# A change to a kernel

A Trainium2 kernel in raw Bass. Each change is traced through the code before it is run; then its result is given, and at the end why.

## The inputs

The reference program's inputs, by name, type and shape:

~~~text
L0_attn_x: float32 [1, 1024, 256]
L0_attn_w_qkv: float32 [256, 768]
L0_attn_w_g: float32 [256, 256]
L0_attn_w_proj: float32 [256, 256]
L0_attn_gn_weight: float32 [256]
L0_attn_gn_bias: float32 [256]
L0_ffn_gate_w: float32 [256, 768]
L0_ffn_up_w: float32 [256, 768]
L0_ffn_down_w: float32 [768, 256]
L0_ffn_gate_scale: float32 [768]
L0_ffn_up_scale: float32 [768]
L0_ffn_down_scale: float32 [256]
~~~

## The kernel

This version passes the check below. Parts that the changes do not touch are left out, as marked.

~~~python
from contextlib import ExitStack
import numpy as np
import concourse.bass as bass
from concourse import mybir
F32, F32R, F16, U32 = mybir.dt.float32, mybir.dt.float32r, mybir.dt.float16, mybir.dt.uint32
ALU = mybir.AluOpType
ACT = mybir.ActivationFunctionType
AX = mybir.AxisListType
P = 128
T, C, I = 1024, 256, 768
H, D = 16, 16
NT = T // P
KC = C // P
NI = I // P
TH = 4
GT = TH * P
NG = NT // TH
HG = 4
EPS = 1e-5
EXP_BITS, HALF_BIT = 0x7F800000, 0x00400000
LIFT = 2.0 ** 20
GRID_MIN = 1.5 * 2.0 ** -6 * LIFT
W_SCALE = 1.125 * 2.0 ** 119
H_SCALE = 2.0 ** -90
F_SCALE = 2.0 ** -60
GRID_SLOTS = 4
CUTS = [0, 128, 384, 512, 768]
PIECES = [(m, a, b) for a, b in zip(CUTS, CUTS[1:]) for m in ("gate", "up")] + [("down", 0, 3), ("down", 3, 6)]
PRODUCTS = ([(g, i) for g in range(NG) for i in range(3)] + [(g, 3) for g in range(NG)]
            + [(g, i) for g in range(NG) for i in range(4, NI)]
            + [(g, i) for g in range(NG, 2 * NG) for i in range(NI)])
PIECES_NEEDED = [2, 4, 4, 6, 8, 8]
REST_ON_POOL = [0, 1, 2, 6, 8, 11]
FUSE_SLOTS = 4
SG_SLOTS = 4
WARM_UP = 5
def rests(n):
    on_pool = sum(j < n for j in REST_ON_POOL)
    return n - on_pool, on_pool
# ... lines 40 to 47 left out
    scale = dim_scale[None, :] ** (pos[:, None] / f(512.0))
# ... lines 49 to 63 left out
def macaron(nc, x, w_qkv, w_g, w_proj, gn_w, gn_b, gate_w, up_w, down_w, gate_s, up_s, down_s,
            rotation_t, mask_t, out):
    with ExitStack() as ctx:
        def sb(name, shape, dt=F32):
            return ctx.enter_context(nc.sbuf_tensor(name, shape, dt))
        def sem(name):
            return ctx.enter_context(nc.semaphore(name))
# ... lines 71 to 73 left out
        grid = sb("grid", [P, GRID_SLOTS, KC * 384])
# ... lines 75 to 119 left out
        raws = {m: raw[:, i * KC * I:(i + 1) * KC * I] for i, m in enumerate(("gate", "up", "down"))}
# ... lines 121 to 125 left out
        v_own = [v2[:, b].rearrange("p (a e) w -> p a (e w)", e=2).rearrange("p a (u w) -> p a u w", w=D)[:, :, 0::3]
                 for b in range(2)]
        def piece(base, q):
            m, a, b = PIECES[q]
            if m == "down":
                return base[:, a * C:b * C].rearrange("p (k n) -> p k n", k=b - a)
            return base.rearrange("p (k n) -> p k n", k=KC)[:, :, a:b]
        def packed(ring, q):
            m, a, b = PIECES[q]
            k, n = (b - a, C) if m == "down" else (KC, b - a)
            return ring[:, q % GRID_SLOTS, 0:k * n].rearrange("p (k n) -> p k n", k=k)
        bank = [ctx.enter_context(nc.psum_tensor(f"bank{i}", [P, 512], F32)) for i in range(8)]
# ... lines 138 to 144 left out
        b_gn = [bank[7]] * (NT - 2) + [bank[6], bank[0]]
        x_in = [sem(f"x_in{n}") for n in range(3)]
        mask_in, rows_in, ds_in = sem("mask_in"), sem("rows_in"), sem("ds_in")
        raw_in = [sem(f"raw_in{q}") for q in range(len(PIECES))]
        wqkv_in, wg_in, wp_in, early_in, late_in, stored = (
            sem(n) for n in ("wqkv_in", "wg_in", "wp_in", "early_in", "late_in", "stored"))
        lifted, exp_done, added, sub_done, w_ready = (
            sem(n) for n in ("lifted", "exp_done", "added", "sub_done", "w_ready"))
        shift_done, h_act = sem("shift_done"), sem("h_act")
        vec_turned, vec_done, ds_done, const_done, v_zero = (
            sem(n) for n in ("vec_turned", "vec_done", "ds_done", "const_done", "v_zero"))
        stats_done, aggr_done, ve_done, rstd_done, h_done, turned = (
            sem(n) for n in ("stats_done", "aggr_done", "ve_done", "rstd_done", "h_done", "turned"))
        hhi_done, hlo_done, gate_done, up_done, silu_done, fuse_done, fhi_done, flo_dve = (
# ... lines 159 to 179 left out
        def _(sp):
            x_dram = x.rearrange("b (g t p) c -> (b g) p t c", g=NG, p=P)
            out_dram = out.rearrange("b (t p) c -> (b t) p c", p=P)
            w_dram = {"gate": gate_w.rearrange("(k p) n -> p k n", p=P), "up": up_w.rearrange("(k p) n -> p k n", p=P),
                      "down": down_w.rearrange("(k p) n -> p k n", p=P)}
            def load_piece(q):
                m, a, b = PIECES[q]
                src = w_dram[m][:, a:b, :] if m == "down" else w_dram[m][:, :, a:b]
                sp.dma_start(piece(raws[m], q), src).then_inc(raw_in[q], 16)
            load_piece(0)
            sp.dma_start(xt[:, 0:2, :], x_dram[0][:, 0:2, :]).then_inc(x_in[0], 16)
            sp.dma_start(xt[:, 2:TH, :], x_dram[0][:, 2:TH, :]).then_inc(x_in[1], 16)
            load_piece(1)
            load_piece(2)
            load_piece(3)
            sp.dma_start(msk[:, :], mask_t).then_inc(mask_in, 16)
            for src, at, n in ((gate_s, 0, NI), (up_s, NI, NI), (gn_w, 2 * NI, KC), (gn_b, 2 * NI + KC, KC)):
                sp.dma_start(rows[at:at + n, :], src.rearrange("(i p) -> i p", p=P)).then_inc(rows_in, 16)
            sp.dma_start(xt[:, TH:NT, :], x_dram[1]).then_inc(x_in[2], 16)
            for q in range(4, len(PIECES)):
                load_piece(q)
            sp.dma_start(ds[:, :], down_s.partition_broadcast(P)).then_inc(ds_in, 16)
            sp.dma_start(wqkv[:, :, :], w_qkv.rearrange("(k p) n -> p k n", p=P)).then_inc(wqkv_in, 16)
            sp.dma_start(wg[:, :, :], w_g.rearrange("(k p) n -> p k n", p=P)).then_inc(wg_in, 16)
            sp.dma_start(wp[:, :, :], w_proj.rearrange("(k p) n -> p k n", p=P)).then_inc(wp_in, 16)
            table = rotation_t.rearrange("(t p) c -> p t c", p=P)
            sp.wait_ge(sub_done, len(PIECES) - 2)
            sp.dma_start(rotation[:, 0:early, :], table[:, 0:early, :]).then_inc(early_in, 16)
            sp.wait_ge(sub_done, len(PIECES))
            sp.dma_start(rotation[:, early:NT, :], table[:, early:NT, :]).then_inc(late_in, 16)
            for t in range(NT):
                sp.wait_ge(out_done, t + 1)
                sp.dma_start(out_dram[t], xt[:, t, :]).then_inc(stored, 16)
            sp.wait_ge(stored, 16 * NT)
        @block.gpsimd
        def _(pool):
            def roots(i):
                a, b = root_groups[i]
                pool.wait_ge(aggr_done, b)
                pool.tensor_scalar(ve[:, a:b], mv[:, a:b, 1], EPS, None, ALU.add).then_inc(ve_done, 1)
                pool.wait_ge(ve_done, i + 1)
                pool.tensor_tensor(rstd[:, a:b], ve[:, a:b], neg_half[:, 0:b - a], ALU.pow).then_inc(rstd_done, 1)
            def rest_f(j):
                pool.wait_ge(fhi_done, j + 1)
                g, i = PRODUCTS[j]
                pool.tensor_tensor(flo[:, g % NG, i, :], fuse[:, j % FUSE_SLOTS, :], fhi[:, g % NG, i, :].bitcast(F32),
                                   ALU.subtract).then_inc(flo_pool, 1)
            def add_down(t):
                pool.wait_ge(yd_done, t + 1)
                pool.tensor_tensor(x1[:, t, :], yd[:, t % 2, :], xt[:, t, :], ALU.add).then_inc(x1_done, 1)
            def group_roots(c):
                pool.wait_ge(gvar_done, c + 1)
                if c >= 1:
                    pool.wait_ge(grstd_done, c)
                pool.tensor_scalar(gve[:, :], gvar[:, :], 1.0 / D, EPS, ALU.mult, ALU.add).then_inc(gve_done, 1)
                pool.wait_ge(gve_done, c + 1)
                if c >= 2:
                    pool.wait_ge(gn_done, c - 1)
                pool.tensor_tensor(grstd[:, c % 2], gve[:, :], neg_half[:, :], ALU.pow).then_inc(grstd_done, 1)
            def add_state(c):
                pool.wait_ge(kvm_done, c + 1)
                if c >= 2:
                    pool.wait_ge(state_done, c - 1)
                    pool.wait_ge(gn_done, c - 1)
                pool.wait_ge(y_half, KC * c)
                pool.tensor_tensor(state[:, (c + 1) % 2], state[:, c % 2], kvm[:, :, :], ALU.add).then_inc(state_done, 1)
            pool.memset(neg_half[:, :], -0.5).then_inc(const_done, 1)
            pool.memset(v2[:, :, :, :], 0.0).then_inc(v_zero, 1)
            pool.wait_ge(const_done, 1)
            roots(0)
            roots(1)
            for n in range(0, 3):
                rest_f(n)
            rest_f(6)
            rest_f(8)
            add_down(0)
            add_down(1)
            roots(2)
            rest_f(11)
            add_down(2)
# ... lines 260 to 276 left out
            group_roots(NT - 2)
            group_roots(NT - 1)
            roots(NG + NT + 2)
            roots(NG + NT + 3)
        @block.scalar
        def _(act):
            def lift(q):
                act.wait_ge(raw_in[q], 16)
                if q >= GRID_SLOTS:
                    act.wait_ge(w_ready, q - GRID_SLOTS + 1)
                nc.scalar.activation(packed(grid, q), piece(raws[PIECES[q][0]], q), ACT.Copy,
                                     scale=LIFT).then_inc(lifted, 1)
            def to_weights(q):
                act.wait_ge(sub_done, q + 1)
                nc.scalar.activation(piece(wr[PIECES[q][0]][:, :], q), packed(grid, q), ACT.Copy,
                                     scale=-W_SCALE).then_inc(w_ready, 1)
            def norm_act(n):
                act.wait_ge(shift_done, n // TH + 1)
                if n >= TH:
                    act.wait_ge(turned, n - TH + 1)
                nc.scalar.activation(h[:, n % TH, :], xt[:, n, :], ACT.Identity, scale=rstd[:, n:n + 1],
                                     bias=shift[:, n:n + 1]).then_inc(h_act, 1)
            def split_h(g, k):
                act.wait_ge(turned, (g if g < NG else g + NG) * TH + TH)
                if g >= NG:
                    act.wait_ge(up_done, NG * NI)
                nc.scalar.activation(hhi[:, k, g % NG, :], turn[g][k][:, :], ACT.Copy, scale=H_SCALE).then_inc(hhi_done, 1)
            def silu(j):
                if j == 0:
                    act.wait_ge(vec_done, 3)
                act.wait_ge(gate_done, j + 1)
                if j >= 2:
                    act.wait_ge(fuse_done, j - 1)
                i = PRODUCTS[j][1]
                nc.scalar.activation(gact[:, j % 2, :], pairs[j // (NG * NI)][j % 2][0][:, :], ACT.Silu,
                                     scale=gate_col[:, i:i + 1]).then_inc(silu_done, 1)
            def split_f(j):
                act.wait_ge(fuse_done, j + 1)
                if j >= NG * NI:
                    act.wait_ge(down_done, NT)
                g, i = PRODUCTS[j]
                nc.scalar.activation(fhi[:, g % NG, i, :], fuse[:, j % FUSE_SLOTS, :], ACT.Copy).then_inc(fhi_done, 1)
            def copy_h2(c):
                act.wait_ge(turned, NT + c + 1)
# ... lines 321 to 323 left out
                nc.scalar.activation(h2[:, c % 2, :, :], b_turn[:, 0:C].rearrange("p (k t) -> p k t", k=KC),
                                     ACT.Copy).then_inc(h2_done, 1)
            def copy_v(c):
                act.wait_ge(vg_done, c + 1)
# ... lines 328 to 332 left out
                nc.scalar.activation(v_own[c % 2], b_vg[:, 0:C].rearrange("p (a e w) -> p a e w", e=2, w=D),
                                     ACT.Copy).then_inc(v_done, 1)
                if c >= SG_SLOTS:
                    act.wait_ge(go_done, c - SG_SLOTS + 1)
                nc.scalar.activation(sg[:, c % SG_SLOTS, :, :], b_vg[:, C:2 * C].rearrange("p (k t) -> p k t", k=KC),
                                     ACT.Silu).then_inc(sg_done, 1)
            def copy_qk(c):
# ... lines 340 to 347 left out
                if c >= 1:
                    act.wait_ge(y_half, KC * c)
                nc.scalar.activation(qT[:, :, :], q_src, ACT.Copy).then_inc(qT_copied, 1)
            def copy_y(c):
                act.wait_ge(y_half, KC * (c + 1))
                if c >= 2:
                    act.wait_ge(y_turned, c - 1)
                nc.scalar.activation(yT[:, c % 2, :, :], b_y.rearrange("p (k t) -> p k t", k=KC),
                                     ACT.Copy).then_inc(yT_done, 1)
            def square(c):
                act.wait_ge(gd_done, c + 1)
# ... lines 359 to 365 left out
                for k in range(KC):
                    last = nc.scalar.activation(ga[:, k, :], b_gn[c][:, C + k * P:C + (k + 1) * P], ACT.Identity,
                                                scale=gnw_col[:, k:k + 1], bias=gnb_col[:, k:k + 1])
                last.then_inc(ga_done, 1)
            act.wait_ge(const_done, 1)
            nc.scalar.activation(warm[:, :], neg_half[:, 0:1], ACT.Silu)
            lift(0)
            to_weights(0)
            lift(1)
            lift(2)
            norm_act(0)
            norm_act(2)
            to_weights(1)
            lift(3)
            split_h(0, 0)
            split_h(0, 1)
            to_weights(2)
            lift(4)
            to_weights(3)
            silu(0)
            lift(5)
            lift(6)
            norm_act(4)
            norm_act(6)
            silu(1)
            lift(7)
            split_h(1, 0)
            split_h(1, 1)
            to_weights(4)
            silu(2)
            split_f(0)
            split_f(1)
            to_weights(5)
            silu(3)
            lift(8)
            split_f(2)
            silu(4)
            to_weights(6)
            split_f(3)
            silu(5)
            lift(9)
            to_weights(7)
            split_f(4)
            silu(6)
            split_f(5)
            silu(7)
            split_f(6)
            to_weights(8)
            silu(8)
            split_f(7)
            split_f(8)
            silu(9)
            to_weights(9)
            silu(10)
            split_f(9)
            split_f(10)
            silu(11)
            split_f(11)
            copy_h2(0)
# ... lines 425 to 463 left out
                if j > j0 + NI:
                    split_f(j - 1)
            split_f(j0 + 2 * NI - 1)
        @block.vector
        def _(dve):
            def grid_step(q):
                dve.wait_ge(lifted, q + 1)
                dve.tensor_scalar(packed(grid, q).bitcast(U32), packed(grid, q).bitcast(U32),
                                  EXP_BITS, HALF_BIT, ALU.bitwise_and, ALU.bitwise_or).then_inc(exp_done, 1)
            def grid_add(q):
                dve.wait_ge(exp_done, q + 1)
                w = piece(raws[PIECES[q][0]], q)
                dve.scalar_tensor_tensor(out=w, in0=packed(grid, q), scalar=GRID_MIN, in1=w,
                                         op0=ALU.max, op1=ALU.add).then_inc(added, 1)
            def grid_sub(q):
                dve.wait_ge(added, q + 1)
                dve.scalar_tensor_tensor(out=packed(grid, q), in0=packed(grid, q), scalar=GRID_MIN,
                                         in1=piece(raws[PIECES[q][0]], q),
                                         op0=ALU.max, op1=ALU.subtract).then_inc(sub_done, 1)
            def shift_rows(g):
                a, b = root_groups[g]
                dve.wait_ge(rstd_done, g + 1)
                dve.scalar_tensor_tensor(out=shift[:, a:b], in0=mv[:, a:b, 0], scalar=-1.0, in1=rstd[:, a:b],
                                         op0=ALU.mult, op1=ALU.mult).then_inc(shift_done, 1)
            def tile_stats(n):
                if n < NT:
                    dve.wait_ge(x_in[min(n // 2, 2)], 16)
                elif n < 2 * NT:
                    dve.wait_ge(x1_done, n - NT + 1)
                else:
                    dve.wait_ge(x2_done, n - 2 * NT + 1)
                src = xt if n < NT else x1
                dve.bn_stats(stats[:, n, :], src[:, n % NT, :]).then_inc(stats_done, 1)
            def mean_var(n):
                dve.wait_ge(stats_done, n + 1)
                dve.bn_aggr(mv[:, n, :], stats[:, n, :]).then_inc(aggr_done, 1)
            def norm_stats(a, b):
                for n in range(a, b):
                    tile_stats(n)
                for n in range(a, b):
                    mean_var(n)
            def turned_vectors():
                dve.wait_ge(vec_turned, 1)
                dve.tensor_scalar(vec[:, 0:NI], bank[7][:, 0:NI], 1.0 / (W_SCALE * H_SCALE), None,
                                  ALU.mult).then_inc(vec_done, 1)
                dve.tensor_scalar(vec[:, NI:2 * NI], bank[7][:, NI:2 * NI], F_SCALE / (W_SCALE * H_SCALE), None,
                                  ALU.mult).then_inc(vec_done, 1)
                dve.tensor_copy(vec[:, 2 * NI:], bank[7][:, 2 * NI:2 * NI + 2 * KC]).then_inc(vec_done, 1)
            def half_scale():
                dve.wait_ge(ds_in, 16)
                dve.tensor_scalar(ds[:, :], ds[:, :], 0.5 / (W_SCALE * F_SCALE), None, ALU.mult).then_inc(ds_done, 1)
            def norm_tile(n):
                dve.wait_ge(rstd_done, roots_until(n))
                if n >= TH:
                    dve.wait_ge(turned, n - TH + 1)
                src = xt if n < NT else x1
                dve.tensor_scalar(h[:, n % TH, :], src[:, n % NT, :], mv[:, n, 0:1], rstd[:, n:n + 1],
                                  ALU.subtract, ALU.mult).then_inc(h_done, 1)
            def norm(a, b):
                for n in range(a, b):
                    norm_tile(n)
            def rest_h(g, k):
                dve.wait_ge(hhi_done, KC * g + k + 1)
                if g >= NG:
                    dve.wait_ge(up_done, NG * NI)
                dve.scalar_tensor_tensor(out=hlo[:, k, g % NG, :], in0=turn[g][k][:, :], scalar=H_SCALE,
                                         in1=hhi[:, k, g % NG, :].bitcast(F32), op0=ALU.mult,
                                         op1=ALU.subtract).then_inc(hlo_done, 1)
            def fuse_up(j):
                dve.wait_ge(up_done, j + 1)
                dve.wait_ge(silu_done, j + 1)
                if j == 0:
                    dve.wait_ge(vec_done, 3)
                last = j - FUSE_SLOTS
                if last >= 0:
                    if last in REST_ON_POOL:
                        dve.wait_ge(flo_pool, rests(last + 1)[1])
                    else:
                        dve.wait_ge(flo_dve, rests(last + 1)[0])
                i = PRODUCTS[j][1]
                dve.scalar_tensor_tensor(out=fuse[:, j % FUSE_SLOTS, :], in0=pairs[j // (NG * NI)][j % 2][1][:, :], scalar=up_col[:, i:i + 1],
                                         in1=gact[:, j % 2, :], op0=ALU.mult, op1=ALU.mult).then_inc(fuse_done, 1)
            def rest_f(j):
                dve.wait_ge(fhi_done, j + 1)
                if j >= NG * NI:
                    dve.wait_ge(down_done, NT)
                g, i = PRODUCTS[j]
                dve.tensor_tensor(flo[:, g % NG, i, :], fuse[:, j % FUSE_SLOTS, :], fhi[:, g % NG, i, :].bitcast(F32),
                                  ALU.subtract).then_inc(flo_dve, 1)
            def scale_down(d):
                dve.wait_ge(down_done, d + 1)
                if d == 0:
                    dve.wait_ge(ds_done, 1)
                if 2 <= d < NT + 2:
                    dve.wait_ge(x1_done, min(d - 1, NT))
                dve.tensor_tensor(yd[:, d % 2, :], downs[d][:, 0:C], ds[:, :], ALU.mult).then_inc(yd_done, 1)
            def add_down(d):
                dve.wait_ge(yd_done, d + 1)
                dve.tensor_tensor(xt[:, d - NT, :], yd[:, d % 2, :], x1[:, d - NT, :], ALU.add).then_inc(out_done, 1)
# ... lines 563 to 574 left out
            def rotate(c):
# ... lines 576 to 583 left out
                dve.tensor_tensor(ro[:, :, 1], rc2[:, :, 1], rs2[:, :, 0], ALU.add).then_inc(rot_done, 1)
            def mask_scores(c, r):
                dve.wait_ge(sc_done, c + 1)
                if c >= 1:
                    dve.wait_ge(y_half, KC * c)
                dve.tensor_tensor(sc[:, r].rearrange("p k m t -> p (k m) t"),
                                  b_sc[r][:, :].rearrange("p (g t) -> p g t", t=P),
                                  causal.unsqueeze(1).to_broadcast([P, 2 * KC, P]), ALU.mult).then_inc(sc_masked, 1)
            def mask_kv(c):
                dve.wait_ge(kv_done, c + 1)
                if c >= 2:
                    dve.wait_ge(state_done, c - 1)
                dst = kvm[:, :, :] if c else state[:, 1]
                dve.tensor_tensor(dst, b_kv.rearrange("p (k d) -> p k d", k=KC),
                                  own.unsqueeze(1).to_broadcast([P, KC, P]), ALU.mult).then_inc(kvm_done, 1)
            def per_head(t):
                return t.rearrange("p (h d) -> p h d", h=H)
            def group_mean(c):
                dve.wait_ge(y_turned, c + 1)
                if c >= 1:
                    dve.wait_ge(gd_done, c)
                dve.tensor_reduce(gsum[:, :], per_head(b_turned_y[c][:, 0:C]), AX.X, ALU.add).then_inc(gsum_done, 1)
                dve.wait_ge(gsum_done, c + 1)
                if c >= 2:
                    dve.wait_ge(gn_done, c - 1)
                dve.scalar_tensor_tensor(out=per_head(gd[:, c % 2]), in0=gsum[:, :].unsqueeze(2).to_broadcast([P, H, D]),
                                         scalar=-1.0 / D, in1=per_head(b_turned_y[c][:, 0:C]),
                                         op0=ALU.mult, op1=ALU.add).then_inc(gd_done, 1)
            def group_var(c):
                dve.wait_ge(gsq_done, c + 1)
                if c >= 1:
                    dve.wait_ge(gve_done, c)
                dve.tensor_reduce(gvar[:, :], per_head(gsq[:, :]), AX.X, ALU.add).then_inc(gvar_done, 1)
            def group_norm(c):
                dve.wait_ge(grstd_done, c + 1)
                if c >= 1:
                    dve.wait_ge(gn_turned, c)
                dve.tensor_tensor(per_head(gn[:, :]), per_head(gd[:, c % 2]),
                                  grstd[:, c % 2].unsqueeze(2).to_broadcast([P, H, D]), ALU.mult).then_inc(gn_done, 1)
            def gated(c):
                dve.wait_ge(ga_done, c + 1)
                dve.wait_ge(sg_done, c + 1)
                if c >= 1:
                    dve.wait_ge(proj_done, c)
                dve.tensor_tensor(go[:, :, :], ga[:, :, :], sg[:, c % SG_SLOTS, :, :], ALU.mult).then_inc(go_done, 1)
            def add_proj(c):
                dve.wait_ge(proj_done, c + 1)
                dve.tensor_tensor(x1[:, c, :], b_gn[c][:, C:2 * C], x1[:, c, :], ALU.add).then_inc(x2_done, 1)
            grid_step(0)
            grid_add(0)
            grid_sub(0)
            tile_stats(0)
            tile_stats(1)
            mean_var(0)
            tile_stats(2)
            mean_var(1)
            tile_stats(3)
            mean_var(2)
            mean_var(3)
            grid_step(1)
            grid_add(1)
            grid_sub(1)
            shift_rows(0)
            norm_tile(1)
            norm_tile(3)
            grid_step(2)
            grid_add(2)
            turned_vectors()
            rest_h(0, 0)
            rest_h(0, 1)
            grid_sub(2)
            grid_step(3)
            grid_add(3)
            grid_sub(3)
            for n in range(4, 8):
                tile_stats(n)
            for n in range(4, 8):
                mean_var(n)
            fuse_up(0)
            grid_step(4)
            grid_add(4)
            grid_sub(4)
            shift_rows(1)
            norm_tile(5)
            norm_tile(7)
            fuse_up(1)
            rest_h(1, 0)
            rest_h(1, 1)
            grid_step(5)
            grid_add(5)
            grid_sub(5)
            fuse_up(2)
            grid_step(6)
            grid_add(6)
            grid_sub(6)
            fuse_up(3)
            grid_step(7)
            grid_add(7)
            fuse_up(4)
            grid_sub(7)
            half_scale()
            fuse_up(5)
            grid_step(8)
            rest_f(3)
            fuse_up(6)
            grid_add(8)
            rest_f(4)
            fuse_up(7)
            grid_sub(8)
            rest_f(5)
            fuse_up(8)
            grid_step(9)
            grid_add(9)
            grid_sub(9)
            rest_f(7)
            fuse_up(9)
            fuse_up(10)
            rest_f(9)
            scale_down(0)
            rest_f(10)
# ... lines 704 to 718 left out
            scale_down(5)
            scale_down(6)
            norm_tile(NT + 2)
            scale_down(7)
            for c in range(NT - 1):
                if c >= 2:
                    group_mean(c - 2)
                    group_var(c - 2)
                rotate_parts(c + 1)
                mask_kv(c)
                mask_scores(c, 0)
                mask_scores(c, 1)
                if c >= 3:
                    add_proj(c - 3)
                if c == NT - 2:
                    norm_stats(2 * NT + TH - 1, 2 * NT + TH)
                if c >= 2:
                    group_norm(c - 2)
                mask_scores(c, 2)
                mask_scores(c, 3)
                if c == NT - 2:
                    norm(2 * NT, 2 * NT + TH - 1)
                rotate(c + 1)
                if c + 3 < NT:
                    norm_stats(NT + c + 3, NT + c + 4)
                elif c == NT - 3:
                    norm_stats(2 * NT, 2 * NT + TH - 1)
                else:
                    norm_tile(2 * NT + TH - 1)
                if c >= 2:
                    gated(c - 2)
                if c + 3 < NT:
                    norm(NT + c + 3, NT + c + 4)
            c, j0 = NT - 1, NG * NI
            group_mean(c - 2)
            group_var(c - 2)
            group_mean(c - 1)
            mask_scores(c, 0)
            mask_scores(c, 1)
            group_var(c - 1)
            add_proj(c - 3)
            mask_scores(c, 2)
            mask_scores(c, 3)
            rest_h(2, 0)
            group_norm(c - 2)
            rest_h(2, 1)
            group_mean(c)
            gated(c - 2)
            group_norm(c - 1)
            group_var(c)
            fuse_up(j0)
            gated(c - 1)
            add_proj(c - 2)
            rest_f(j0)
            fuse_up(j0 + 1)
            norm_stats(2 * NT + TH, 2 * NT + TH + 1)
            group_norm(c)
            add_proj(c - 1)
            norm_stats(2 * NT + TH + 1, 2 * NT + TH + 2)
            gated(c)
            rest_f(j0 + 1)
            fuse_up(j0 + 2)
            add_proj(c)
            norm_stats(3 * NT - 2, 3 * NT)
            norm(2 * NT + TH, 3 * NT - 2)
            fuse_up(j0 + 3)
            rest_f(j0 + 2)
            norm(3 * NT - 2, 3 * NT)
            rest_f(j0 + 3)
            fuse_up(j0 + 4)
            rest_f(j0 + 4)
            fuse_up(j0 + 5)
            rest_h(3, 0)
            rest_h(3, 1)
            rest_f(j0 + 5)
            for i in range(NI):
                fuse_up(j0 + NI + i)
                if i:
                    rest_f(j0 + NI + i - 1)
                if i in (0, 1):
# ... lines 799 to 807 left out
        def _(pe):
            def keep_busy(n):
                for _ in range(n):
                    pe.matmul(bank[6][:, 0:C], zeros[:, 0:P], zeros[:, 0:C], start=True, stop=True)
            def turn_h(g):
                n0 = (g if g < NG else g + NG) * TH
                if g == 1:
                    pe.wait_ge(hlo_done, KC)
                if g == 2:
                    pe.wait_ge(rs_done, NT)
                    pe.wait_ge(sg_done, NT)
                if g == 3:
                    pe.wait_ge(gd_done, NT)
                    pe.wait_ge(x2_done, NT - 1)
                for t in range(TH):
                    if g < NG and t % 2 == 0:
                        pe.wait_ge(h_act, g * TH // 2 + t // 2 + 1)
                    else:
                        pe.wait_ge(h_done, normed_until(n0 + t))
                    for k in range(KC):
                        mm = pe.transpose(turn[g][k][:, t * P:(t + 1) * P], h[:, (n0 + t) % TH, k * P:(k + 1) * P], ident)
                    mm.then_inc(turned, 1)
            def first_gate_up():
                pe.wait_ge(hhi_done, KC)
                for half in (hhi, hlo):
                    if half is hlo:
                        pe.wait_ge(hlo_done, KC)
                    for m in ("gate", "up"):
                        pe.wait_ge(w_ready, 1 if m == "gate" else PIECES_NEEDED[0])
                        for k in range(KC):
                            mm = pe.matmul(pairs[0][0][m == "up"][:, :], wr[m][:, k * I:k * I + P], half[:, k, 0, :],
# ... lines 839 to 841 left out
            def gate_up(j, parts=("gate", "up")):
                g, i = PRODUCTS[j]
                if g < NG:
                    pe.wait_ge(w_ready, PIECES_NEEDED[i])
                if i == 0:
                    pe.wait_ge(hhi_done, KC * (g + 1))
                if j >= 2:
                    pe.wait_ge(silu_done, j - 1)
                    pe.wait_ge(fuse_done, j - 1)
                if j == NG * NI:
                    pe.wait_ge(hlo_done, KC * (NG + 1))
                elif j == NG * NI + 1:
                    pe.wait_ge(sc_masked, HG * NT)
                for m in parts:
                    dst = pairs[g // NG][j % 2][m == "up"]
                    for half in (hhi, hlo):
                        if half is hlo:
                            pe.wait_ge(hlo_done, KC * (g + 1))
                        for k in range(KC):
                            mm = pe.matmul(dst[:, :], wr[m][:, k * I + i * P:k * I + (i + 1) * P], half[:, k, g % NG, :],
                                           start=(k == 0 and half is hhi), stop=(k == KC - 1 and half is hlo))
                    mm.then_inc(gate_done if m == "gate" else up_done, 1)
            def down(d, first=0, last=NI):
                g, t = divmod(d, TH)
                n = products_until(g, last - 1)
                pe.wait_ge(flo_dve, rests(n)[0])
                pe.wait_ge(flo_pool, rests(n)[1])
                if d == 0:
                    pe.wait_ge(w_ready, len(PIECES) - 1 if last <= NI // 2 else len(PIECES))
                if first == 0:
                    if d == 1:
                        pe.wait_ge(vec_done, 3)
                    elif 2 <= d < NT or NT + 2 <= d < NT + 6:
                        pe.wait_ge(yd_done, d - 1)
                    elif d == NT:
                        pe.wait_ge(gd_done, NT - 1)
                        pe.wait_ge(x2_done, NT - 2)
                    elif d == NT + 1:
                        pe.wait_ge(x2_done, NT)
                    elif d >= NT + 6:
                        pe.wait_ge(hlo_done, 2 * NG * KC)
                for i in range(first, last):
                    for half in (fhi, flo):
                        mm = pe.matmul(downs[d][:, 0:C], half[:, g % NG, i, t * P:(t + 1) * P],
                                       wr["down"][:, i * C:(i + 1) * C],
                                       start=(i == 0 and half is fhi), stop=(i == NI - 1 and half is flo))
                if last == NI:
                    mm.then_inc(down_done, 1)
# ... lines 890 to 924 left out
            def turn_qk(c):
                pe.wait_ge(rot_done, 2 * (c + 1))
                if c == 0:
                    pe.wait_ge(fuse_done, NG * NI)
                else:
                    pe.wait_ge(sc_masked, HG * (c - 1) + 1)
                for a in range(2 * KC):
                    mm = pe.transpose(b_qkT[:, a * P:(a + 1) * P], rot[:, c % 2, a * P:(a + 1) * P], ident)
                mm.then_inc(qk_turned, 1)
# ... lines 934 to 948 left out
            def values(c, k):
                if k == 0:
                    pe.wait_ge(v_done, c + 1)
                    if c < NT - 1:
                        pe.wait_ge(kvm_done, c + 1)
                    if c >= 1:
                        pe.wait_ge(yT_done, c)
                        pe.wait_ge(qT_copied, c + 1)
                    if c >= 2:
                        pe.wait_ge(state_done, c - 1)
                if c >= 1:
                    pe.matmul(b_y[:, k * P:(k + 1) * P], state[:, c % 2, k, :], qT[:, k, :], start=True, stop=False,
                              skip_group_check=True)
                for r in range(HG):
                    pe.wait_ge(sc_masked, c * HG + r + 1)
                    for m in range(2):
                        hd = (k * HG + r) * 2 + m
                        mm = pe.matmul(b_y[r * 2 * D:(r + 1) * 2 * D, k * P:(k + 1) * P], v2[:, c % 2, hd, :],
                                       sc[:, r, k, m, :], start=(c == 0 and m == 0), stop=(m == 1), skip_group_check=True)
                mm.then_inc(y_half, 1)
# ... lines 969 to 980 left out
            def turn_y(c):
# ... lines 982 to 984 left out
                elif c == NT - 1:
                    pe.wait_ge(sc_masked, HG * NT)
                elif c == NT - 2:
                    pe.wait_ge(gd_done, c)
# ... lines 989 to 997 left out
            def turn_gn(c):
                pe.wait_ge(gn_done, c + 1)
                if c == NT - 1:
                    pe.wait_ge(yT_done, NT)
                elif c == NT - 2:
                    pe.wait_ge(sc_masked, HG * NT)
                elif c >= 1:
                    pe.wait_ge(x2_done, c)
                pe.wait_ge(gd_done, NT - 1 if c >= NT - 3 else c + 1)
                for k in range(KC):
                    mm = pe.transpose(b_gn[c][:, C + k * P:C + (k + 1) * P], gn[:, k * P:(k + 1) * P], ident)
                mm.then_inc(gn_turned, 1)
            def project_out(c):
                pe.wait_ge(go_done, c + 1)
                if c == 0:
                    pe.wait_ge(wp_in, 16)
                pe.wait_ge(gd_done, NT - 1 if c >= NT - 4 else c + 2)
                pe.wait_ge(ga_done, c + 1)
                for k in range(KC):
# ... lines 1017 to 1022 left out
            pe.wait_ge(mask_in, 16)
            pe.wait_ge(rows_in, 16 * 4)
            pe.transpose(bank[7][:, 0:2 * NI + 2 * KC], rows[:, :], ident[0:2 * NI + 2 * KC, 0:2 * NI + 2 * KC]).then_inc(vec_turned, 1)
            turn_h(0)
            keep_busy(1)
            first_gate_up()
            keep_busy(4)
            gate_up(1)
            gate_up(2)
            keep_busy(1)
            turn_h(1)
            keep_busy(1)
            for j in range(3, 9):
                gate_up(j)
            down(0, 0, NI // 2)
            down(1, 0, NI // 2)
            gate_up(9)
            gate_up(10)
# ... lines 1041 to 1058 left out
            for c in range(NT - 1):
                scores(c)
                if c >= 3:
                    project_out(c - 3)
                project_vg(c + 1)
                if c + 2 < NT:
                    turn_h2(c + 2)
                if c >= 2:
                    turn_gn(c - 2)
                values(c, 0)
                values(c, 1)
                if c >= 1:
                    turn_y(c - 1)
                turn_qk(c + 1)
                if c + 2 < NT:
                    project_qk(c + 2)
                if c + 1 < NT - 1:
                    update_state(c + 1)
            c, j0 = NT - 1, NG * NI
            turn_h(2)
# ... lines 1079 to 1100 left out
            down(NT + 1)
            gate_up(j0 + NI + 1)
            down(NT + 2)
            down(NT + 3)
            for j in range(j0 + NI + 2, j0 + 2 * NI):
                gate_up(j)
            d = NT + TH
            down(d, 0, NI - 2)
            for d in range(NT + TH + 1, 2 * NT):
                down(d, 0, NI - 2)
                down(d - 1, NI - 2)
            down(2 * NT - 1, NI - 2)
_INS = ["L0_attn_x", "L0_attn_w_qkv", "L0_attn_w_g", "L0_attn_w_proj", "L0_attn_gn_weight", "L0_attn_gn_bias",
        "L0_ffn_gate_w", "L0_ffn_up_w", "L0_ffn_down_w", "L0_ffn_gate_scale", "L0_ffn_up_scale", "L0_ffn_down_scale"]
def kernel(**inputs):
    import concourse.bacc as bacc
    from concourse.bass_utils import run_bass_kernel_spmd
    nc = bacc.Bacc("TRN2", target_bir_lowering=False, num_devices=1)
# ... lines 1119 to 1121 left out
    for name, a in given.items():
        arrays[f"in_{name}"] = a
        args.append(nc.dram_tensor(f"in_{name}", a.shape, mybir.dt.from_np(a.dtype), kind="ExternalInput").ap())
    out = nc.dram_tensor("out", (1, T, C), F32, kind="ExternalOutput").ap()
# ... lines 1126 to 1129 left out
~~~

## The check

Each version is built for the chip and then run in the instruction-level simulator with its race detector on. The run must end, and the outputs must be finite and agree with the reference within bounds. A version can fail by a data race, a semaphore race, a deadlock, NaN or inf, wrong values, a read of memory that it has not written, or a refusal by the build. The simulator fills memory that was never written with NaN and refuses most reads of bytes that still belong to an earlier tile.

## Change 1, to the kernel above

~~~diff
--- before.py
+++ after.py
@@ -19,17 +19,20 @@
 EPS = 1e-5
 EXP_BITS, HALF_BIT = 0x7F800000, 0x00400000
 LIFT = 2.0 ** 20
-GRID_MIN = 1.5 * 2.0 ** -6 * LIFT
+GRID_MIN = 1.5 * 2.0 ** -6
 W_SCALE = 1.125 * 2.0 ** 119
 H_SCALE = 2.0 ** -90
 F_SCALE = 2.0 ** -60
-GRID_SLOTS = 4
-CUTS = [0, 128, 384, 512, 768]
+GRID_SLOTS = 3
+CUTS = [0, 128, 384, 768]
 PIECES = [(m, a, b) for a, b in zip(CUTS, CUTS[1:]) for m in ("gate", "up")] + [("down", 0, 3), ("down", 3, 6)]
-PRODUCTS = ([(g, i) for g in range(NG) for i in range(3)] + [(g, 3) for g in range(NG)]
-            + [(g, i) for g in range(NG) for i in range(4, NI)]
+SUB_ON_POOL = [0, 2, 4, 6]
+def subs(n):
+    on_pool = sum(q < n for q in SUB_ON_POOL)
+    return n - on_pool, on_pool
+PRODUCTS = ([(g, i) for g in range(NG) for i in range(3)] + [(g, i) for g in range(NG) for i in range(3, NI)]
             + [(g, i) for g in range(NG, 2 * NG) for i in range(NI)])
-PIECES_NEEDED = [2, 4, 4, 6, 8, 8]
+PIECES_NEEDED = [2, 4, 4, 6, 6, 6]
 REST_ON_POOL = [0, 1, 2, 6, 8, 11]
 FUSE_SLOTS = 4
 SG_SLOTS = 4
@@ -148,8 +151,8 @@
         raw_in = [sem(f"raw_in{q}") for q in range(len(PIECES))]
         wqkv_in, wg_in, wp_in, early_in, late_in, stored = (
             sem(n) for n in ("wqkv_in", "wg_in", "wp_in", "early_in", "late_in", "stored"))
-        lifted, exp_done, added, sub_done, w_ready = (
-            sem(n) for n in ("lifted", "exp_done", "added", "sub_done", "w_ready"))
+        exp_done, clip_done, added, sub_dve, sub_pool, w_ready = (
+            sem(n) for n in ("exp_done", "clip_done", "added", "sub_dve", "sub_pool", "w_ready"))
         shift_done, h_act = sem("shift_done"), sem("h_act")
         vec_turned, vec_done, ds_done, const_done, v_zero = (
             sem(n) for n in ("vec_turned", "vec_done", "ds_done", "const_done", "v_zero"))
@@ -190,11 +193,11 @@
             sp.dma_start(xt[:, 0:2, :], x_dram[0][:, 0:2, :]).then_inc(x_in[0], 16)
             sp.dma_start(xt[:, 2:TH, :], x_dram[0][:, 2:TH, :]).then_inc(x_in[1], 16)
             load_piece(1)
-            load_piece(2)
-            load_piece(3)
             sp.dma_start(msk[:, :], mask_t).then_inc(mask_in, 16)
             for src, at, n in ((gate_s, 0, NI), (up_s, NI, NI), (gn_w, 2 * NI, KC), (gn_b, 2 * NI + KC, KC)):
                 sp.dma_start(rows[at:at + n, :], src.rearrange("(i p) -> i p", p=P)).then_inc(rows_in, 16)
+            load_piece(2)
+            load_piece(3)
             sp.dma_start(xt[:, TH:NT, :], x_dram[1]).then_inc(x_in[2], 16)
             for q in range(4, len(PIECES)):
                 load_piece(q)
@@ -203,9 +206,11 @@
             sp.dma_start(wg[:, :, :], w_g.rearrange("(k p) n -> p k n", p=P)).then_inc(wg_in, 16)
             sp.dma_start(wp[:, :, :], w_proj.rearrange("(k p) n -> p k n", p=P)).then_inc(wp_in, 16)
             table = rotation_t.rearrange("(t p) c -> p t c", p=P)
-            sp.wait_ge(sub_done, len(PIECES) - 2)
+            sp.wait_ge(sub_dve, subs(len(PIECES) - 2)[0])
+            sp.wait_ge(sub_pool, subs(len(PIECES) - 2)[1])
             sp.dma_start(rotation[:, 0:early, :], table[:, 0:early, :]).then_inc(early_in, 16)
-            sp.wait_ge(sub_done, len(PIECES))
+            sp.wait_ge(sub_dve, subs(len(PIECES))[0])
+            sp.wait_ge(sub_pool, subs(len(PIECES))[1])
             sp.dma_start(rotation[:, early:NT, :], table[:, early:NT, :]).then_inc(late_in, 16)
             for t in range(NT):
                 sp.wait_ge(out_done, t + 1)
@@ -213,6 +218,10 @@
             sp.wait_ge(stored, 16 * NT)
         @block.gpsimd
         def _(pool):
+            def subtract(q):
+                pool.wait_ge(added, q + 1)
+                pool.tensor_tensor(packed(grid, q), piece(raws[PIECES[q][0]], q), packed(grid, q),
+                                   ALU.subtract).then_inc(sub_pool, 1)
             def roots(i):
                 a, b = root_groups[i]
                 pool.wait_ge(aggr_done, b)
@@ -246,10 +255,14 @@
             pool.memset(neg_half[:, :], -0.5).then_inc(const_done, 1)
             pool.memset(v2[:, :, :, :], 0.0).then_inc(v_zero, 1)
             pool.wait_ge(const_done, 1)
+            subtract(0)
             roots(0)
+            subtract(2)
             roots(1)
+            subtract(4)
             for n in range(0, 3):
                 rest_f(n)
+            subtract(6)
             rest_f(6)
             rest_f(8)
             add_down(0)
@@ -280,16 +293,13 @@
             roots(NG + NT + 3)
         @block.scalar
         def _(act):
-            def lift(q):
-                act.wait_ge(raw_in[q], 16)
-                if q >= GRID_SLOTS:
-                    act.wait_ge(w_ready, q - GRID_SLOTS + 1)
-                nc.scalar.activation(packed(grid, q), piece(raws[PIECES[q][0]], q), ACT.Copy,
-                                     scale=LIFT).then_inc(lifted, 1)
             def to_weights(q):
-                act.wait_ge(sub_done, q + 1)
+                if q in SUB_ON_POOL:
+                    act.wait_ge(sub_pool, subs(q + 1)[1])
+                else:
+                    act.wait_ge(sub_dve, subs(q + 1)[0])
                 nc.scalar.activation(piece(wr[PIECES[q][0]][:, :], q), packed(grid, q), ACT.Copy,
-                                     scale=-W_SCALE).then_inc(w_ready, 1)
+                                     scale=W_SCALE).then_inc(w_ready, 1)
             def norm_act(n):
                 act.wait_ge(shift_done, n // TH + 1)
                 if n >= TH:
@@ -369,53 +379,40 @@
                 last.then_inc(ga_done, 1)
             act.wait_ge(const_done, 1)
             nc.scalar.activation(warm[:, :], neg_half[:, 0:1], ACT.Silu)
-            lift(0)
             to_weights(0)
-            lift(1)
-            lift(2)
+            to_weights(1)
             norm_act(0)
             norm_act(2)
-            to_weights(1)
-            lift(3)
             split_h(0, 0)
             split_h(0, 1)
             to_weights(2)
-            lift(4)
+            silu(0)
             to_weights(3)
-            silu(0)
-            lift(5)
-            lift(6)
+            silu(1)
             norm_act(4)
             norm_act(6)
-            silu(1)
-            lift(7)
             split_h(1, 0)
             split_h(1, 1)
+            split_f(0)
+            silu(2)
+            split_f(1)
             to_weights(4)
-            silu(2)
-            split_f(0)
-            split_f(1)
+            silu(3)
+            split_f(2)
             to_weights(5)
-            silu(3)
-            lift(8)
-            split_f(2)
             silu(4)
-            to_weights(6)
+            silu(5)
             split_f(3)
-            silu(5)
-            lift(9)
-            to_weights(7)
             split_f(4)
             silu(6)
             split_f(5)
+            to_weights(6)
             silu(7)
-            split_f(6)
-            to_weights(8)
             silu(8)
-            split_f(7)
-            split_f(8)
+            for n in range(6, 9):
+                split_f(n)
             silu(9)
-            to_weights(9)
+            to_weights(7)
             silu(10)
             split_f(9)
             split_f(10)
@@ -467,19 +464,22 @@
         @block.vector
         def _(dve):
             def grid_step(q):
-                dve.wait_ge(lifted, q + 1)
-                dve.tensor_scalar(packed(grid, q).bitcast(U32), packed(grid, q).bitcast(U32),
+                dve.wait_ge(raw_in[q], 16)
+                if q >= GRID_SLOTS:
+                    dve.wait_ge(w_ready, q - GRID_SLOTS + 1)
+                dve.tensor_scalar(packed(grid, q).bitcast(U32), piece(raws[PIECES[q][0]], q).bitcast(U32),
                                   EXP_BITS, HALF_BIT, ALU.bitwise_and, ALU.bitwise_or).then_inc(exp_done, 1)
+            def grid_clip(q):
+                dve.wait_ge(exp_done, q + 1)
+                dve.tensor_scalar(packed(grid, q), packed(grid, q), GRID_MIN, LIFT, ALU.max, ALU.mult).then_inc(clip_done, 1)
             def grid_add(q):
-                dve.wait_ge(exp_done, q + 1)
+                dve.wait_ge(clip_done, q + 1)
                 w = piece(raws[PIECES[q][0]], q)
-                dve.scalar_tensor_tensor(out=w, in0=packed(grid, q), scalar=GRID_MIN, in1=w,
-                                         op0=ALU.max, op1=ALU.add).then_inc(added, 1)
-            def grid_sub(q):
+                dve.tensor_tensor(w, w, packed(grid, q), ALU.add).then_inc(added, 1)
+            def subtract(q):
                 dve.wait_ge(added, q + 1)
-                dve.scalar_tensor_tensor(out=packed(grid, q), in0=packed(grid, q), scalar=GRID_MIN,
-                                         in1=piece(raws[PIECES[q][0]], q),
-                                         op0=ALU.max, op1=ALU.subtract).then_inc(sub_done, 1)
+                dve.tensor_tensor(packed(grid, q), piece(raws[PIECES[q][0]], q), packed(grid, q),
+                                  ALU.subtract).then_inc(sub_dve, 1)
             def shift_rows(g):
                 a, b = root_groups[g]
                 dve.wait_ge(rstd_done, g + 1)
@@ -630,8 +630,8 @@
                 dve.wait_ge(proj_done, c + 1)
                 dve.tensor_tensor(x1[:, c, :], b_gn[c][:, C:2 * C], x1[:, c, :], ALU.add).then_inc(x2_done, 1)
             grid_step(0)
+            grid_clip(0)
             grid_add(0)
-            grid_sub(0)
             tile_stats(0)
             tile_stats(1)
             mean_var(0)
@@ -641,60 +641,60 @@
             mean_var(2)
             mean_var(3)
             grid_step(1)
+            grid_clip(1)
             grid_add(1)
-            grid_sub(1)
+            subtract(1)
+            grid_step(2)
             shift_rows(0)
             norm_tile(1)
             norm_tile(3)
-            grid_step(2)
+            grid_clip(2)
             grid_add(2)
             turned_vectors()
             rest_h(0, 0)
             rest_h(0, 1)
-            grid_sub(2)
             grid_step(3)
+            grid_clip(3)
             grid_add(3)
-            grid_sub(3)
-            for n in range(4, 8):
+            subtract(3)
+            for n in range(4, 7):
                 tile_stats(n)
-            for n in range(4, 8):
+            mean_var(4)
+            fuse_up(0)
+            tile_stats(7)
+            for n in range(5, 8):
                 mean_var(n)
-            fuse_up(0)
             grid_step(4)
-            grid_add(4)
-            grid_sub(4)
+            grid_clip(4)
+            fuse_up(1)
             shift_rows(1)
             norm_tile(5)
             norm_tile(7)
-            fuse_up(1)
+            grid_add(4)
             rest_h(1, 0)
             rest_h(1, 1)
+            fuse_up(2)
             grid_step(5)
+            grid_clip(5)
+            fuse_up(3)
             grid_add(5)
-            grid_sub(5)
-            fuse_up(2)
+            fuse_up(4)
+            subtract(5)
             grid_step(6)
-            grid_add(6)
-            grid_sub(6)
-            fuse_up(3)
-            grid_step(7)
-            grid_add(7)
-            fuse_up(4)
-            grid_sub(7)
             half_scale()
             fuse_up(5)
-            grid_step(8)
+            grid_clip(6)
+            grid_add(6)
             rest_f(3)
             fuse_up(6)
-            grid_add(8)
+            grid_step(7)
             rest_f(4)
+            grid_clip(7)
             fuse_up(7)
-            grid_sub(8)
             rest_f(5)
+            grid_add(7)
             fuse_up(8)
-            grid_step(9)
-            grid_add(9)
-            grid_sub(9)
+            subtract(7)
             rest_f(7)
             fuse_up(9)
             fuse_up(10)
@@ -722,22 +722,17 @@
             scale_down(7)
             for c in range(NT - 1):
                 if c >= 2:
-                    group_mean(c - 2)
                     group_var(c - 2)
                 rotate_parts(c + 1)
                 mask_kv(c)
-                mask_scores(c, 0)
-                mask_scores(c, 1)
+                for r in range(HG):
+                    mask_scores(c, r)
                 if c >= 3:
                     add_proj(c - 3)
+                if c >= 2:
+                    group_norm(c - 2)
                 if c == NT - 2:
                     norm_stats(2 * NT + TH - 1, 2 * NT + TH)
-                if c >= 2:
-                    group_norm(c - 2)
-                mask_scores(c, 2)
-                mask_scores(c, 3)
-                if c == NT - 2:
-                    norm(2 * NT, 2 * NT + TH - 1)
                 rotate(c + 1)
                 if c + 3 < NT:
                     norm_stats(NT + c + 3, NT + c + 4)
@@ -747,18 +742,19 @@
                     norm_tile(2 * NT + TH - 1)
                 if c >= 2:
                     gated(c - 2)
+                if c >= 1:
+                    group_mean(c - 1)
                 if c + 3 < NT:
-                    norm(NT + c + 3, NT + c + 4)
+                    norm_tile(NT + c + 3)
+                elif c == NT - 3:
+                    norm(2 * NT, 2 * NT + TH - 1)
             c, j0 = NT - 1, NG * NI
-            group_mean(c - 2)
+            group_mean(c - 1)
             group_var(c - 2)
-            group_mean(c - 1)
-            mask_scores(c, 0)
-            mask_scores(c, 1)
+            for r in range(HG):
+                mask_scores(c, r)
             group_var(c - 1)
             add_proj(c - 3)
-            mask_scores(c, 2)
-            mask_scores(c, 3)
             rest_h(2, 0)
             group_norm(c - 2)
             rest_h(2, 1)
@@ -771,10 +767,9 @@
             add_proj(c - 2)
             rest_f(j0)
             fuse_up(j0 + 1)
-            norm_stats(2 * NT + TH, 2 * NT + TH + 1)
             group_norm(c)
             add_proj(c - 1)
-            norm_stats(2 * NT + TH + 1, 2 * NT + TH + 2)
+            norm_stats(2 * NT + TH, 2 * NT + TH + 2)
             gated(c)
             rest_f(j0 + 1)
             fuse_up(j0 + 2)
@@ -786,10 +781,10 @@
             norm(3 * NT - 2, 3 * NT)
             rest_f(j0 + 3)
             fuse_up(j0 + 4)
+            rest_h(3, 0)
+            rest_h(3, 1)
             rest_f(j0 + 4)
             fuse_up(j0 + 5)
-            rest_h(3, 0)
-            rest_h(3, 1)
             rest_f(j0 + 5)
             for i in range(NI):
                 fuse_up(j0 + NI + i)
@@ -1026,12 +1021,11 @@
             turn_h(0)
             keep_busy(1)
             first_gate_up()
-            keep_busy(4)
+            keep_busy(3)
             gate_up(1)
             gate_up(2)
-            keep_busy(1)
             turn_h(1)
-            keep_busy(1)
+            keep_busy(2)
             for j in range(3, 9):
                 gate_up(j)
             down(0, 0, NI // 2)
@@ -1063,13 +1057,13 @@
                 project_vg(c + 1)
                 if c + 2 < NT:
                     turn_h2(c + 2)
+                values(c, 0)
                 if c >= 2:
                     turn_gn(c - 2)
-                values(c, 0)
                 values(c, 1)
+                turn_qk(c + 1)
                 if c >= 1:
                     turn_y(c - 1)
-                turn_qk(c + 1)
                 if c + 2 < NT:
                     project_qk(c + 2)
                 if c + 1 < NT - 1:
@@ -1104,12 +1098,11 @@
             down(NT + 3)
             for j in range(j0 + NI + 2, j0 + 2 * NI):
                 gate_up(j)
-            d = NT + TH
-            down(d, 0, NI - 2)
-            for d in range(NT + TH + 1, 2 * NT):
+            for d in range(NT + TH, 2 * NT - 1):
                 down(d, 0, NI - 2)
-                down(d - 1, NI - 2)
-            down(2 * NT - 1, NI - 2)
+            for d in range(NT + TH, 2 * NT - 1):
+                down(d, NI - 2)
+            down(2 * NT - 1)
 _INS = ["L0_attn_x", "L0_attn_w_qkv", "L0_attn_w_g", "L0_attn_w_proj", "L0_attn_gn_weight", "L0_attn_gn_bias",
         "L0_ffn_gate_w", "L0_ffn_up_w", "L0_ffn_down_w", "L0_ffn_gate_scale", "L0_ffn_up_scale", "L0_ffn_down_scale"]
 def kernel(**inputs):
~~~

### Trace

1. The hunks, in order.
   - Constants: GRID_MIN loses its factor LIFT; GRID_SLOTS goes 4 to 3; CUTS has one cut fewer, so PIECES goes from 10 to 8; SUB_ON_POOL and `subs` are new; PRODUCTS and PIECES_NEEDED are recast.
   - Semaphores: `lifted` and `sub_done` go; `clip_done`, `sub_dve` and `sub_pool` come.
   - SP: pieces 2 and 3 load after the mask and the rows; the rotation loads wait on two subtract counters.
   - Pool: `subtract(q)` for 0, 2, 4, 6 is placed between roots and rests.
   - ACT: `lift` goes; `to_weights` waits on either counter, with a positive scale; the order of silu, split_f and to_weights changes.
   - DVE: `grid_step` reads raw; `grid_clip` is new; `grid_add` and `subtract` are plain tensor_tensor; the early order, the chunk loop and the tail are reordered.
   - PE: keep_busy counts, turn_gn against values, turn_qk against turn_y, and the last down calls change.

2. Do the new pieces fit? PIECES is 0 gate 0:128, 1 up 0:128, 2 gate 128:384, 3 up 128:384, 4 gate 384:768, 5 up 384:768, 6 down 0:3, 7 down 3:6. The widest slot use is KC*384 = 768 elements, and down takes 3*256 = 768. `grid = sb("grid", [P, GRID_SLOTS, KC * 384])` holds 768 per slot. Closed.

3. Is a slot reused too soon? `grid_step(3)` writes slot 0 and waits `w_ready` >= 1, which is to_weights(0), the last reader of piece 0. `grid_step(5)` writes slot 2 after w_ready >= 3, and `grid_step(7)` writes slot 1 after w_ready >= 5. to_weights runs in order 0 to 7 on ACT, so the count names the piece. Closed by `dve.wait_ge(w_ready, q - GRID_SLOTS + 1)`.

4. Is the chain inside a piece ordered? Step to clip is held by exp_done >= q+1, clip to add by clip_done >= q+1, add to subtract by added >= q+1. All three are incremented on DVE in piece order. The Pool subtract reads raw and grid in SBUF, legal for Pool. The value is (w + G) - G with G = LIFT * max(grid, GRID_MIN), so the sign is now positive, and `scale=W_SCALE` matches. Closed.

5. Do the two subtract counters name the right piece? subs(1) = (0, 1), subs(2) = (1, 1), subs(3) = (1, 2), subs(4) = (2, 2), subs(6) = (3, 3), subs(8) = (4, 4). to_weights(5) thus waits `sub_dve` >= 3, which only DVE subtracts 1, 3 and 5 can supply. The counts are right; whether the engine orders let them arrive is the next question.

6. First trips of the queues. DVE: step, clip and add 0; stats 0 to 3; step, clip and add 1; subtract(1), sub_dve = 1; grid_step(2). Pool: subtract(0), sub_pool = 1; roots(0). ACT: to_weights(0), to_weights(1), w_ready = 2; then norm_act waits shift_done, which DVE shift_rows(0) gives after roots(0). DVE norm_tile(1) and (3) follow, PE turn_h(0) gives turned = 4, and ACT split_h gives hhi_done = 2. DVE does clip and add 2, turned_vectors, rest_h(0, ·), then step, clip and add 3 and subtract(3): sub_dve = 2. Nothing sticks here.

7. Next trip. ACT to_weights(2) has sub_pool >= 2 from Pool subtract(2), which follows roots(0). silu(0) follows first_gate_up (partly left out; the printed waits hhi_done, hlo_done >= 2 and w_ready 1 and 2 are met). DVE fuse_up(0) gives fuse_done = 1. ACT to_weights(3) has sub_dve >= 2: w_ready = 4. PE gate_up(1) needs PIECES_NEEDED[1] = 4: met. silu(1) gives silu_done = 2. DVE step and clip 4 pass w_ready >= 2, and fuse_up(1) gives fuse_done = 2. shift_rows(1) waits on Pool roots(1), which stands before subtract(4), so no circle arises. norm tiles, grid_add(4) and rest_h(1, ·) follow; ACT norm_act(4), norm_act(6) and split_h(1, ·) pair with PE turn_h(1).

8. Middle trip. ACT: split_f(0), silu(2), split_f(1), then to_weights(4) with sub_pool >= 3 from Pool subtract(4), added >= 5 being met: w_ready = 5. Then silu(3), then split_f(2). DVE: fuse_up(2), then grid_step(5) with w_ready >= 3 met, grid_clip(5), then fuse_up(3) with silu_done >= 4 from silu(3). gate_up(3) is (1, 0) and needs w_ready 2 and silu_done and fuse_done >= 2: met. Then grid_add(5). All of this runs.

9. Which comes next on each queue? ACT, after the diff, reads `to_weights(4)`, `silu(3)`, `split_f(2)`, `to_weights(5)`, `silu(4)`. DVE reads `grid_add(5)`, `fuse_up(4)`, `subtract(5)`, `grid_step(6)`.
   - ACT stands at to_weights(5): 5 is not in SUB_ON_POOL, so it runs `act.wait_ge(sub_dve, subs(q + 1)[0])` with 3. sub_dve is 2.
   - The third increment is DVE subtract(5), placed behind fuse_up(4).
   - fuse_up(4) runs `dve.wait_ge(silu_done, j + 1)`, that is 5. silu_done is 4.
   - The fifth increment is silu(4), placed on ACT behind to_weights(5).

   Each engine has one instruction stream of its own, and the Trainium skill's overview says the engines synchronise only through semaphores; its advanced page has an engine instruction wait for its semaphore in a queue, and its PSUM page calls the ScalarE and VectorE queues strict FIFO. So silu(4) cannot overtake to_weights(5), nor subtract(5) overtake fuse_up(4). No other line increments sub_dve or silu_done before then. The two wait for ever, on every schedule.

10. Could an earlier order in the file rescue this? The old DVE list had grid_sub(5) before fuse_up(2), and the diff removes that line. The only new `subtract(5)` call is the one after `fuse_up(4)`. The Pool list has 0, 2, 4 and 6 only. The circle stands.

11. What the halt leaves behind. Pool waits in subtract(6) for added >= 7, after rest_f(0) to (2). PE waits in a gate_up for silu_done: gate_up(6) needs silu_done >= 5. SP waits for the subtract counts.

12. Remaining places, briefly.
   - Chunk loop: group_mean(c-1) runs for c = 1 to 6, then once more at c = 7, so every mean from 0 to 6 is made once and group_mean(7) later. turn_y, square and scores are partly left out, so their waits are not judged.
   - turn_gn(c-2) after values(c, 0) waits gn_done >= c-1, which group_norm(c-2) supplies after the four masks; values(c, 0) needs those masks and no gn_done, so no circle shows.
   - `down(2 * NT - 1)` with first = 0 takes the `hlo_done` branch with 2*NG*KC = 8, the full count. The halt precedes all of these.

13. Is anything met before the halt? Grid and raw operands up to piece 5 are SBUF fp32, or u32 for the bitwise step; PE reads written weights under w_ready; grid and raw accesses are ordered by steps 3 and 4. No race, unwritten read or refusal shows in the printed lines before fuse_up(4).

14. Weighing. The circle between ACT `to_weights(5)` and DVE `fuse_up(4)` is certain and does not depend on timing. Nothing seen ranks earlier. The forecast is a deadlock.

Verdict before the run: it deadlocks (chance of passing: 3 in 100).

### Result

The version deadlocked.

~~~text
DeadlockException: Deadlock detected!
simulate(): machine quiescent with 18 timeline(s) still parked — deadlock:
  core 0 I-121: parked on SemWait { wait: SyncWait { sync_type: semaphore, id: 122, ant_name: Some("added"), wait_mode: sem_ge_imm, wait_value: Some(7), wait_reg: None }, receive_overhead_ns: 35 }
  core 0 I-1538: parked on SemWait { wait: SyncWait { sync_type: semaphore, id: 125, ant_name: Some("w_ready"), wait_mode: sem_ge_imm, wait_value: Some(6), wait_reg: None }, receive_overhead_ns: 12 }
  core 0 I-315: parked on SemWait { wait: SyncWait { sync_type: semaphore, id: 123, ant_name: Some("sub_dve"), wait_mode: sem_ge_imm, wait_value: Some(3), wait_reg: None }, receive_overhead_ns: 8 }
[cut]
~~~

## Trying a fix

Step 9 found it. The `sub_dve` 3 line fits ACT `to_weights(5)` or SP's equal wait; `added` 7 is Pool `subtract(6)`, `w_ready` 6 is PE `gate_up(6)`. The message is cut. DVE `subtract(5)` must precede `fuse_up(4)`.

~~~diff
--- before.py
+++ after.py
@@ -679,6 +679,6 @@
             fuse_up(3)
             grid_add(5)
+            subtract(5)
             fuse_up(4)
-            subtract(5)
             grid_step(6)
             half_scale()
~~~

`subtract(5)` then needs only `added` >= 6, given by `grid_add(5)` just before it, so `to_weights(5)` and `silu(4)` can run. Counts and slots stay. Pieces 6 and 7 trace through without a circle, since `silu(6)` precedes `to_weights(6)` and `silu(9)` precedes `to_weights(7)`. The main risk is the reordered chunk loop and tail, such as the earlier `norm` or `rest_h(3, 0)`, whose partners on Pool and ACT are left out. Chance of passing: 66 in 100.

The patched version passed the check.

The pass confirms that with `subtract(5)` ahead of `fuse_up(4)` nothing else stops the run, the reordered chunk loop and tail included; the patched version was not run on a chip. The patch cures the fault and drops no wait. The try's "must precede" is too strict: by the printed waits, moving `silu(4)` ahead of `to_weights(5)` on ScalarE would open the circle as well. It gives up one placement of the change: `fuse_up(4)` can no longer run before piece 5 is subtracted. No hunk was tested alone.

## Why change 1 failed

The deciding rule is code plus a skill page: the waits and the call order come from the code, and the Trainium skill's PSUM page calls both queues strict FIFO. Before the change, `grid_sub(5)` stood ahead of `fuse_up(2)` on VectorE, so the result that `to_weights(5)` needed never lay behind a product whose `silu` came later on ScalarE. A chip would hang too (not run); the hang guide lists unsatisfiable semaphore waits.

The trace in hindsight. Step 9 decided it, and the run bears it out.

Step 11 is false in "PE waits in a gate_up for silu_done": `gate_up(6)` is product (0, 3) and first runs `pe.wait_ge(w_ready, PIECES_NEEDED[i])` with 6, while `w_ready` is 5. Its Pool wait is right.

The result settles that nothing earlier stops the run. Step 12 set aside partly left-out functions; the patched version's pass shows that its later orders do not deadlock in the simulator.

To carry over. When two in-order engines' call lists are reordered, list for each wait the call that makes its last increment, and check that no pair of calls stands crossed, directly or through a third engine: here `to_weights(5)` before `silu(4)` on one engine and `fuse_up(4)` before `subtract(5)` on the other.
